# A change to a kernel

A Trainium2 kernel in Tile for eight cores. Each change is traced through the code before it is run; then its result is given, and at the end why.

## The inputs

From the reference program:

~~~python
kernel_name = 'mk_sandwich_d1_jaxref_r4_6f7050'
~~~

The reference program's inputs, by name, type and shape, before any split over the cores:

~~~text
L0_attn_x: bfloat16 [2, 2048, 256]
L0_attn_w_qkv: bfloat16 [256, 768]
L0_attn_w_proj: bfloat16 [256, 256]
L0_attn_q_gamma: bfloat16 [16]
L0_attn_q_beta: bfloat16 [16]
L0_attn_k_gamma: bfloat16 [16]
L0_attn_k_beta: bfloat16 [16]
L0_ffn_router_w: bfloat16 [8, 256]
L0_ffn_experts_bias: bfloat16 [8]
L0_ffn_w1: bfloat16 [8, 256, 512]
L0_ffn_w3: bfloat16 [8, 256, 512]
L0_ffn_w2: bfloat16 [8, 512, 256]
L0_ffn_sw1: bfloat16 [1, 256, 512]
L0_ffn_sw3: bfloat16 [1, 256, 512]
L0_ffn_sw2: bfloat16 [1, 512, 256]
~~~

## The kernel

This version passes the check below.

~~~python
import concourse.bass as bass
import concourse.tile as tile
from concourse import mybir
from concourse.masks import make_identity
from collections import defaultdict
from contextlib import ExitStack
from types import GeneratorType
F32 = mybir.dt.float32
BF = mybir.dt.bfloat16
HF = mybir.dt.float16
U32 = mybir.dt.uint32
I32 = mybir.dt.int32
ALU = mybir.AluOpType
ACTF = mybir.ActivationFunctionType
AX = mybir.AxisListType
ET = mybir.EngineType
EPS = 1e-5
P = 128
NB = 4
NT = 16
H = 16
D = 16
C = 256
E = 9
HID = 512
RSQRT_MAGIC = float(0x5F3759DF)
DONE = object()
SAFE = 80.0
def input_shard_spec():
    return {"L0_attn_x": ("core_a", None, None)}
def kernel(tc, ins, outs):
    nc = tc.nc
    out = outs[0]
    x = ins["L0_attn_x"]
    V, S, G, PE, SY = nc.vector, nc.scalar, nc.gpsimd, nc.tensor, nc.sync
    with ExitStack() as ctx:
        const = ctx.enter_context(tc.sbuf_pool(name="const", bufs=1))
        work = ctx.enter_context(tc.sbuf_pool(name="work", bufs=2))
        small = ctx.enter_context(tc.sbuf_pool(name="small", bufs=4))
        ptp = ctx.enter_context(tc.sbuf_pool(name="ptp", bufs=4))
        pss = ctx.enter_context(tc.psum_pool(name="pss", bufs=2))
        psa = ctx.enter_context(tc.psum_pool(name="psa", bufs=1))
        psx = ctx.enter_context(tc.psum_pool(name="psx", bufs=3))
        pid = SY.partition_id()
        gq = const.tile([P, D], BF, name="gq")
        bq = const.tile([P, D], BF, name="bq")
        gk = const.tile([P, D], BF, name="gk")
        wqkv = const.tile([P, 2, 768], BF, name="wqkv")
        S.dma_start(out=gq[:], in_=ins["L0_attn_q_gamma"][:].partition_broadcast(P))
        S.dma_start(out=bq[:], in_=ins["L0_attn_q_beta"][:].partition_broadcast(P))
        S.dma_start(out=gk[:], in_=ins["L0_attn_k_gamma"][:].partition_broadcast(P))
        S.dma_start(out=wqkv[:], in_=ins["L0_attn_w_qkv"][:, :].rearrange("(c p) n -> p c n", p=P))
        xt = const.tile([P, NT, C], BF, name="xt")
        for j in range(4):
            off = ((pid + j) % 4) * 512
            SY.dma_start(out=xt[:, 4 * j:4 * j + 4], in_=x[0, bass.ds(off, 512), :].rearrange("(p n) d -> p n d", n=4))
        ident = const.tile([P, P], BF, name="ident")
        make_identity(nc, ident[:])
        cmo = const.tile([P, P], BF, name="cmo")
        cmd = const.tile([P, P], BF, name="cmd")
        G.memset(cmo[:], -1.0 / C)
        G.tensor_tensor(cmd[:], ident[:], cmo[:], ALU.add)
        identh = const.tile([P, P], HF, name="identh")
        KT = const.tile([P, 4, 2048], HF, name="KT")
        QT = const.tile([P, 4, 4, 512], HF, name="QT")
        VA = const.tile([P, NT, H, D + 1], HF, name="VA")
        shift = const.tile([P, NB, H], HF, name="shift")
        kaug = [const.tile([P, H, 32], HF, name=f"kaug{i}") for i in range(6)]
        qaug = const.tile([P, H, 32], HF, name="qaug")
        nhalf = const.tile([P, 1], F32, name="nhalf")
        G.memset(nhalf[:], -0.5)
        for t in kaug + [qaug]:
            G.memset(t[:].bitcast(U32), 0)
        for t in kaug:
            G.memset(t[:, :, D], 1.0)
        rsx = const.tile([P, NT], F32, name="rsx")
        G.memset(QT[:, 2].bitcast(U32), 0)
        G.memset(QT[:, 3].bitcast(U32), 0)
        G.memset(VA[:, :, :, D], 1.0)
        iota8 = const.tile([P, 8], F32, name="iota8")
        G.iota(iota8[:], [[1, 8]], base=0, channel_multiplier=0, allow_small_or_imprecise_dtypes=True)
        ebias = const.tile([P, 8], BF, name="ebias")
        rw = const.tile([8, C], BF, name="rw")
        rwT = const.tile([P, 2, 8], HF, name="rwT")
        wp = const.tile([P, 2, C], BF, name="wp")
        w1 = const.tile([P, E, 2, HID], BF, name="w1")
        w3 = const.tile([P, E, 2, HID], BF, name="w3")
        w2 = const.tile([P, E, 4, C], BF, name="w2")
        SY.dma_start(out=wp[:], in_=ins["L0_attn_w_proj"][:, :].rearrange("(c p) n -> p c n", p=P))
        SY.dma_start(out=ebias[:], in_=ins["L0_ffn_experts_bias"][:].partition_broadcast(P))
        SY.dma_start(out=rw[:], in_=ins["L0_ffn_router_w"][:, :])
        for e in [8] + list(range(8)):
            if e == 8:
                a, b, c = ins["L0_ffn_sw1"][0, :, :], ins["L0_ffn_sw3"][0, :, :], ins["L0_ffn_sw2"][0, :, :]
            else:
                a, b, c = ins["L0_ffn_w1"][e, :, :], ins["L0_ffn_w3"][e, :, :], ins["L0_ffn_w2"][e, :, :]
            SY.dma_start(out=w1[:, e], in_=a.rearrange("(c p) h -> p c h", p=P))
            SY.dma_start(out=w3[:, e], in_=b.rearrange("(c p) h -> p c h", p=P))
            SY.dma_start(out=w2[:, e], in_=c.rearrange("(k p) d -> p k d", p=P))
        wcs = {k: const.tile([P, 2, 768], HF, name=k + "wc") for k in ("", "f")}
        pf = [""]
        def wmm(ps, lo, off=0):
            for m in range(2):
                for k in range(2):
                    PE.matmul(ps[:, m, off:off + 256], lhsT=cmd[:] if k == m else cmo[:], rhs=wqkv[:, k, lo:lo + 256],
                              start=k == 0, stop=k == 1)
        def centre(ps, lo, off):
            wc = wcs[pf[0]]
            src = ps[:, :, off:off + 256].rearrange("p c (h d) -> p c h d", d=D)
            mw = small.tile([P, 2, H], F32, name="mw")
            V.tensor_reduce(mw[:], src, AX.X, ALU.add)
            for c in range(2):
                V.scalar_tensor_tensor(wc[:, c, lo:lo + 256].rearrange("p (h d) -> p h d", d=D),
                                       mw[:, c].unsqueeze(2).broadcast_to([P, H, D]), -1.0 / D, src[:, c],
                                       ALU.mult, ALU.add)
        qab = const.tile([P, 2, D], F32, name="qab")
        qa, qb = qab[:, 0, :], qab[:, 1, :]
        flag = const.tile([P, 1], I32, name="flag")
        def q_affine():
            V.scalar_tensor_tensor(qa, gq[:], 0.25, gk[:], ALU.mult, ALU.mult)
            V.scalar_tensor_tensor(qb, bq[:], 0.25, gk[:], ALU.mult, ALU.mult)
            am = small.tile([P, 2], F32, name="am")
            V.tensor_reduce(am[:], qab[:], AX.X, ALU.max, apply_absolute_value=True)
            V.tensor_scalar(flag[:], am[:, 0:1], am[:, 1:2], SAFE / 32.0, ALU.add, ALU.is_gt)
            mb = small.tile([P, 1], F32, name="mb")
            V.tensor_scalar(mb[:], am[:, 0:1], am[:, 1:2], -16.0, ALU.add, ALU.mult)
            V.tensor_copy(shift[:].rearrange("p n h -> p (n h)"), mb[:].broadcast_to([P, NB * H]))
        def rsqrt(dst, v, shape):
            y = small.tile(shape, F32, name="ry")
            V.tensor_scalar(y[:].bitcast(I32), v.bitcast(I32), -0.5, RSQRT_MAGIC, ALU.mult, ALU.add)
            yield
            for it in range(2):
                a = small.tile(shape, F32, name="ra")
                V.scalar_tensor_tensor(a[:], y[:], -0.5, y[:], ALU.mult, ALU.mult)
                yield
                V.tensor_tensor(a[:], a[:], v, ALU.mult)
                yield
                last, y = y, None if it else small.tile(shape, F32, name="ry")
                V.scalar_tensor_tensor(dst if it else y[:], a[:], 1.5, last[:], ALU.add, ALU.mult)
                yield
        def stats(src, dst):
            finish(stats_steps(src, dst))
        def stats_steps(src, dst):
            k = len(src)
            mv = small.tile([P, k, 2], F32, name=f"xmv{k}")
            for i, t in enumerate(src):
                st = small.tile([P, 6], F32, name="st")
                V.bn_stats(st[:], t)
                yield
                V.bn_aggr(mv[:, i, :], st[:])
                yield
            ve = small.tile([P, k], F32, name=f"xve{k}")
            V.tensor_scalar(ve[:], mv[:, :, 1], EPS, None, ALU.add)
            G.tensor_tensor(dst, ve[:], nhalf[:].broadcast_to([P, k]), ALU.pow)
        def xstats(tb, k):
            stats([xt[:, tb + i, :] for i in range(k)], rsx[:, tb:tb + k])
        def xstats_act(tb, k):
            mv = small.tile([P, 2, k], F32, name="amv")
            for i in range(k):
                junk = work.tile([P, C], F32, name="junk")
                S.activation(junk[:], xt[:, tb + i, :], ACTF.Copy, scale=-1.0 / C, accum_out=mv[:, 0, i:i + 1])
            yield
            for i in range(k):
                junk = work.tile([P, C], F32, name="junk")
                S.activation(junk[:], xt[:, tb + i, :], ACTF.Square, bias=mv[:, 0, i:i + 1], accum_out=mv[:, 1, i:i + 1])
            yield
            ve = small.tile([P, k], F32, name="ave")
            V.tensor_scalar(ve[:], mv[:, 1, :], 1.0 / C, EPS, ALU.mult, ALU.add)
            G.tensor_tensor(rsx[:, tb:tb + k], ve[:], nhalf[:].broadcast_to([P, k]), ALU.pow)
        xTs, kin, kss, kau = {}, {}, {}, {}
        def xtrans(px, src):
            for i, t in enumerate(src):
                for c in range(2):
                    PE.transpose(px[:, c, i, :], t[:, c * P:(c + 1) * P], ident[:])
        def stA(pr, pool=psx, tag="x"):
            px = pool.tile([P, 2, 2, P], BF, name=tag)
            xtrans(px, [xt[:, 2 * pr + i, :] for i in range(2)])
            if pr < 2:
                xT = const.tile([P, 2, 2, P], BF, name=f"xTo{pr}")
            else:
                xT = work.tile([P, 2, 2, P], BF, name="xT", bufs=4)
            xTs[pr] = xT
            yield
            (S.copy if pr == 0 else V.tensor_copy)(xT[:], px[:])
        def kv(pr, i):
            t = psx.tile([P, 512], F32, name="x")
            for c in range(2):
                PE.matmul(t[:], lhsT=xTs[pr][:, c, i, :], rhs=wcs[""][:, c, 256:768], start=c == 0, stop=c == 1)
            return t
        def evac_kv(pr, i, t, k_only=False):
            if i == 0:
                kin[pr] = work.tile([P, 2, C], HF, name="kin", bufs=3)
            rs = rsx[:, 2 * pr + i:2 * pr + i + 1]
            S.activation(kin[pr][:, i, :], t[:, :C], ACTF.Copy, scale=rs)
            if not k_only:
                evac_v(pr, i, t)
        def evac_v(pr, i, t):
            rs = rsx[:, 2 * pr + i:2 * pr + i + 1]
            S.activation(VA[:, 2 * pr + i, :, :D], t[:, C:].rearrange("p (h d) -> p h d", d=D), ACTF.Copy, scale=rs)
        def ksum(pr, i):
            if i == 0:
                kss[pr] = small.tile([P, 2, H], F32, name="kss")
            sq = work.tile([P, C], HF, name=pf[0] + "sq", bufs=3)
            G.tensor_tensor(sq[:], kin[pr][:, i, :], kin[pr][:, i, :], ALU.mult)
            yield
            V.tensor_reduce(kss[pr][:, i, :], sq[:].rearrange("p (h d) -> p h d", d=D), AX.X, ALU.add)
        def stB(pr, i, first=G):
            t = kv(pr, i)
            yield
            evac_kv(pr, i, t)
            yield from ksum(pr, i)
            if i == 1:
                knorm(pr, first)
        def kslot(pr):
            return kaug[:2] if pf[0] else kaug[2 * (pr % 3):2 * (pr % 3) + 2]
        def kscale(eng, pr, i, rs):
            eng.tensor_tensor(kau[pr][i][:, :, :D], kin[pr][:, i, :].rearrange("p (h d) -> p h d", d=D),
                              rs.unsqueeze(2).broadcast_to([P, H, D]), ALU.mult)
        def knorm(pr, first=G):
            finish(knorm_steps(pr, first))
        def knorm_steps(pr, first=G):
            kau[pr] = kslot(pr)
            v = small.tile([P, 2, H], F32, name="kv")
            V.tensor_scalar(v[:], kss[pr][:], 1.0 / D, EPS, ALU.mult, ALU.add)
            rs = small.tile([P, 2, H], F32, name="krs")
            yield
            yield from rsqrt(rs[:], v[:], [P, 2, H])
            for i in range(2):
                kscale(G if i else first, pr, i, rs[:, i, :])
        def stC(pr, blocks=(0, 1), dst=None):
            pt = psx.tile([P, 4, len(blocks), P], HF, name="x")
            for k, i in enumerate(blocks):
                for g in range(4):
                    PE.transpose(pt[:, g, k, :], kau[pr][i][:, 4 * g:4 * g + 4, :].rearrange("p h d -> p (h d)"), identh[:])
            if dst is None:
                lo = (2 * pr + blocks[0]) * P
                dst = KT[:, :, lo:lo + len(blocks) * P]
            return V.tensor_copy(dst.rearrange("p g (i t) -> p g i t", t=P), pt[:])
        def qmm(xT):
            pq = psx.tile([P, 512], F32, name="x")
            for c in range(2):
                PE.matmul(pq[:, :C], lhsT=xT[:, c, :], rhs=wcs[pf[0]][:, c, :256], start=c == 0, stop=c == 1)
            return pq
        def qscale(rs, pq, rq, sh):
            q1 = work.tile([P, H, D], F32, name=pf[0] + "q1")
            V.scalar_tensor_tensor(q1[:], pq[:, :C].rearrange("p (h d) -> p h d", d=D), rs,
                                   qa.unsqueeze(1).broadcast_to([P, H, D]), ALU.mult, ALU.mult)
            yield
            V.tensor_tensor(q1[:], q1[:], rq.unsqueeze(2).broadcast_to([P, H, D]), ALU.mult)
            V.tensor_tensor(qaug[:, :, :D], q1[:], qb.unsqueeze(1).broadcast_to([P, H, D]), ALU.add)
            if sh is not None:
                V.tensor_copy(qaug[:, :, D], sh)
        def stQ(xT, rs, sh):
            pq = qmm(xT)
            yield
            sq = work.tile([P, C], F32, name=pf[0] + "sqq")
            S.activation(sq[:], pq[:, :C], ACTF.Square, scale=rs)
            rq = small.tile([P, H], F32, name="rq")
            sc = qscale(rs, pq, rq[:], sh)
            next(sc)
            ss = small.tile([P, H], F32, name="ssq")
            V.tensor_reduce(ss[:], sq[:].rearrange("p (h d) -> p h d", d=D), AX.X, ALU.add)
            vq = small.tile([P, H], F32, name="vq")
            V.tensor_scalar(vq[:], ss[:], 1.0 / D, EPS, ALU.mult, ALU.add)
            finish(rsqrt(rq[:], vq[:], [P, H]))
            finish(sc)
        def stQn(n):
            return stQ(xTs[n // 2][:, :, n % 2, :], rsx[:, n:n + 1], shift[:, n, :])
        def stQT(cols, gs=slice(0, 4)):
            pt = psx.tile([P, 4, P], HF, name="x")
            for g in range(gs.start, gs.stop):
                PE.transpose(pt[:, g, :], qaug[:, 4 * g:4 * g + 4, :].rearrange("p h d -> p (h d)"), identh[:])
            for r in range(4):
                rows = slice(32 * r, 32 * r + 32)
                V.tensor_copy(QT[rows, r, gs, cols], pt[rows, gs])
        def finish(gen):
            for _ in gen or ():
                pass
        avs, pts = {}, {}
        def tiled(i):
            return i >= 32 and i % 32 >= 12
        def qk(i):
            n, tb, p = i // 32, (i // 2) % 16, i % 2
            s = pss.tile([P, 1024], F32, name="s")
            if not tiled(i):
                for b in range(2):
                    PE.matmul(s[:, b * 512:(b + 1) * 512], lhsT=KT[:, 2 * p + b, tb * P:(tb + 1) * P],
                              rhs=QT[:, :, 2 * p + b, n * P:(n + 1) * P], start=True, stop=True)
                return s
            for g in range(4):
                for b in range(2):
                    r = 2 * p + b
                    PE.matmul(s[:, b * 512 + g * P:b * 512 + (g + 1) * P],
                              lhsT=KT[32 * r:32 * r + 32, g, tb * P:(tb + 1) * P],
                              rhs=QT[32 * r:32 * r + 32, r, g, n * P:(n + 1) * P], start=True, stop=True)
            return s
        def av(i):
            pt = pts.pop(i)
            n, tb, p = i // 32, (i // 2) % 16, i % 2
            if i % 32 == 0:
                avs[n] = psa.tile([P, H, D + 1], F32, name="av")
            a = avs[n]
            for k in range(8):
                h = 4 * (k % 4) + 2 * p + k // 4 if tiled(i) else 8 * p + k
                PE.matmul(a[:, h, :], lhsT=pt[:, k * P:(k + 1) * P], rhs=VA[:, tb, h, :],
                          start=(i % 32 == 0 and k == 0), stop=(tb == NT - 1), skip_group_check=True)
        def ln_stats(src):
            st = small.tile([P, 6], F32, name="lst")
            V.bn_stats(st[:], src)
            mv = small.tile([P, 2], F32, name="lmv")
            V.bn_aggr(mv[:], st[:])
            ve = small.tile([P, 1], F32, name="ve")
            V.tensor_scalar(ve[:], mv[:, 1:2], EPS, None, ALU.add)
            rs = small.tile([P, 1], F32, name="lrs")
            G.tensor_tensor(rs[:], ve[:], nhalf[:], ALU.pow)
            return mv, rs
        blk = defaultdict(dict)
        def h_out(n):
            B, a = blk[n], avs[n]
            rec = small.tile([P, H], F32, name="rec")
            V.reciprocal(rec[:], a[:, :, D])
            B["o"] = work.tile([P, H, D], HF, name="o")
            V.tensor_tensor(B["o"][:], a[:, :, :D], rec[:].unsqueeze(2).broadcast_to([P, H, D]), ALU.mult)
        def h_oT(n):
            B = blk[n]
            po = psx.tile([P, 2, P], HF, name="x")
            for c in range(2):
                PE.transpose(po[:, c, :], B["o"][:, 8 * c:8 * c + 8, :].rearrange("p h d -> p (h d)"), identh[:])
            B["oT"] = work.tile([P, 2, P], HF, name="oT")
            V.tensor_copy(B["oT"][:], po[:])
        def h_proj(n):
            B = blk[n]
            pp = psx.tile([P, 512], F32, name="x")
            for c in range(2):
                PE.matmul(pp[:, :C], lhsT=B["oT"][:, c, :], rhs=wp[:, c, :], start=c == 0, stop=c == 1)
            mv, rs = ln_stats(pp[:, :C])
            t = work.tile([P, C], F32, name="t")
            V.tensor_scalar(t[:], pp[:, :C], mv[:, 0:1], rs[:], ALU.subtract, ALU.mult)
            x1 = work.tile([P, C], F32, name="x1", bufs=3)
            V.tensor_tensor(x1[:], t[:], xt[:, n, :], ALU.add)
            mv, rs = ln_stats(x1[:])
            xn = work.tile([P, C], HF, name="xn")
            V.tensor_scalar(xn[:], x1[:], mv[:, 0:1], rs[:], ALU.subtract, ALU.mult)
            B["x1"], B["xn"] = x1, xn
        def h_xT(n):
            B = blk[n]
            px = psx.tile([P, 2, P], HF, name="x")
            for c in range(2):
                PE.transpose(px[:, c, :], B["xn"][:, c * P:(c + 1) * P], identh[:])
            B["xT"] = work.tile([P, 2, P], HF, name="x2T")
            V.tensor_copy(B["xT"][:], px[:])
        def h_router(n):
            B = blk[n]
            pl = psx.tile([P, 512], F32, name="x")
            for i in range(2):
                PE.matmul(pl[:, :8], lhsT=B["xT"][:, i, :], rhs=rwT[:, i, :], start=i == 0, stop=i == 1)
            lg = small.tile([P, 8], F32, name="lg")
            V.tensor_tensor(lg[:], pl[:, :8], ebias[:], ALU.add)
            mx = small.tile([P, 8], F32, name="mx")
            V.max(mx[:], lg[:])
            ix = small.tile([P, 8], U32, name="ix")
            V.max_index(ix[:], mx[:], lg[:])
            dl = small.tile([P, 1], F32, name="dl")
            V.tensor_tensor(dl[:], mx[:, 0:1], mx[:, 1:2], ALU.subtract)
            ixf = small.tile([P, 2], F32, name="ixf")
            V.tensor_copy(ixf[:], ix[:, 0:2])
            B["dl"], B["ixf"] = dl, ixf
        def h_weights(n):
            B = blk[n]
            th0 = small.tile([P, 1], F32, name="th0")
            S.activation(th0[:], B["dl"][:], ACTF.Tanh, scale=0.5)
            wa = small.tile([P, 1], F32, name="wa")
            V.tensor_scalar(wa[:], th0[:], 1.0, 0.25, ALU.add, ALU.mult)
            wb = small.tile([P, 1], F32, name="wb")
            V.tensor_scalar(wb[:], wa[:], -1.0, 0.5, ALU.mult, ALU.add)
            cw1 = small.tile([P, 8], F32, name="cw1")
            V.tensor_scalar(cw1[:], iota8[:], B["ixf"][:, 0:1], wa[:], ALU.is_equal, ALU.mult)
            cw2 = small.tile([P, 8], F32, name="cw2")
            V.tensor_scalar(cw2[:], iota8[:], B["ixf"][:, 1:2], wb[:], ALU.is_equal, ALU.mult)
            B["cw"] = small.tile([P, 8], F32, name="cw")
            V.tensor_tensor(B["cw"][:], cw1[:], cw2[:], ALU.add)
        order = [8] + list(range(8))
        def m_half(n, ei, half, silu):
            B, e = blk[n], order[ei]
            gu = psx.tile([P, 2, 2, P], F32, name="x")
            for wi, w in enumerate((w1, w3)):
                for k in range(2):
                    hb = 2 * half + k
                    for c in range(2):
                        PE.matmul(gu[:, wi, k, :], lhsT=w[:, e, c, hb * P:(hb + 1) * P], rhs=B["xT"][:, c, :],
                                  start=c == 0, stop=c == 1)
            yield
            if half == 0:
                B["h", ei] = work.tile([P, 4, P], BF, name="h", bufs=3)
            h = B["h", ei][:, 2 * half:2 * half + 2, :]
            th = work.tile([P, 2, P], F32, name="th", bufs=3)
            if silu:
                S.activation(th[:], gu[:, 0], ACTF.Silu)
                V.scalar_tensor_tensor(h, th[:], 2.0, gu[:, 1], ALU.mult, ALU.mult)
            else:
                S.activation(th[:], gu[:, 0], ACTF.Tanh, scale=0.5)
                sg = work.tile([P, 2, P], F32, name="sg", bufs=3)
                V.scalar_tensor_tensor(sg[:], th[:], 1.0, gu[:, 0], ALU.add, ALU.mult)
                V.tensor_tensor(h, sg[:], gu[:, 1], ALU.mult)
        def m_down(n, ei):
            B, e = blk[n], order[ei]
            h = B.pop(("h", ei))
            py = psx.tile([P, 512], F32, name="x")
            for k in range(4):
                PE.matmul(py[:, :C], lhsT=h[:, k, :], rhs=w2[:, e, k, :], start=k == 0, stop=k == 3)
            if ei == 0:
                B["acc"] = work.tile([P, C], F32, name="acc")
                V.tensor_scalar(B["acc"][:], py[:, :C], 0.5, None, ALU.mult)
            else:
                V.scalar_tensor_tensor(B["acc"][:], py[:, :C], B["cw"][:, e:e + 1], B["acc"][:], ALU.mult, ALU.add)
        def m_final(n):
            B = blk[n]
            mv, rs = ln_stats(B["acc"][:])
            t = work.tile([P, C], F32, name="t")
            V.tensor_scalar(t[:], B["acc"][:], mv[:, 0:1], rs[:], ALU.subtract, ALU.mult)
            mine = work.tile([P, C], BF, name="mine")
            V.tensor_tensor(mine[:], t[:], B["x1"][:], ALU.add)
            every = work.tile([P, 8, C], BF, name="every", bufs=2)
            with tc.collective(replica_groups=[list(range(8))], shared_outs=[every[:]], sems=1) as cc:
                (recv,) = cc.sems
                cc.remote_dma_broadcast_einops(every[:], mine[:], remote_sem=recv, repeat="R p f -> S p R f")
                cc.wait_inc(recv, 16, acquire=[every[:]])
            SY.dma_start(out=out[:, :, :].flatten().rearrange("(r p n d) -> n p r d", r=8, p=P, n=4)[n], in_=every[:])
        def router_w():
            prw = psx.tile([P, 2, 8], BF, name="x")
            for c in range(2):
                PE.transpose(prw[:, c, :], rw[:, c * P:(c + 1) * P], ident[:8, :8])
            V.tensor_copy(rwT[:], prw[:])
        def true_max():
            pf[0] = "f"
            ps = pss.tile([P, 2, 512], F32, name="s")
            for lo in (256, 0):
                wmm(ps, lo, lo)
                centre(ps, lo, lo)
            with tc.For_i(0, 8, 1) as j:
                xj = xt[:, bass.ds(j * 2, 2), :]
                rs = small.tile([P, 2], F32, name="frs")
                stats([xj[:, i, :] for i in range(2)], rs[:])
                px = psx.tile([P, 2, 2, P], BF, name="x")
                xtrans(px, [xj[:, i, :] for i in range(2)])
                xT = work.tile([P, 2, 2, P], BF, name="fxT")
                V.tensor_copy(xT[:], px[:])
                kin["f"] = work.tile([P, 2, C], HF, name="fkin")
                for i in range(2):
                    t = psx.tile([P, 512], F32, name="x")
                    for c in range(2):
                        PE.matmul(t[:, :C], lhsT=xT[:, c, i, :], rhs=wcs["f"][:, c, 256:512], start=c == 0, stop=c == 1)
                    S.activation(kin["f"][:, i, :], t[:, :C], ACTF.Copy, scale=rs[:, i:i + 1])
                    finish(ksum("f", i))
                knorm("f")
                stC("f", dst=KT[:, :, bass.ds(j * (2 * P), 2 * P)])
            with tc.For_i(0, NB, 1) as n:
                xn = xt[:, bass.ds(n, 1), :]
                rs = small.tile([P, 1], F32, name="frs1")
                stats([xn[:, 0, :]], rs[:])
                px = psx.tile([P, 2, 1, P], BF, name="x")
                xtrans(px, [xn[:, 0, :]])
                xT = work.tile([P, 2, P], BF, name="fxT1")
                V.tensor_copy(xT[:], px[:, :, 0, :])
                zero = small.tile([P, H], F32, name="zero")
                V.memset(zero[:], 0.0)
                finish(stQ(xT, rs[:], zero[:]))
                stQT(slice(0, P))
                mxs = small.tile([P, H, 2], F32, name="mxs")
                for h in range(H):
                    g, r = h // 4, h % 4
                    for c in range(2):
                        s = pss.tile([P, 1024], F32, name="s")
                        for k in range(2):
                            lo = c * 1024 + k * 512
                            PE.matmul(s[:, k * 512:(k + 1) * 512], lhsT=QT[32 * r:32 * r + 32, r, g, :P],
                                      rhs=KT[32 * r:32 * r + 32, g, lo:lo + 512], start=True, stop=True)
                        V.tensor_reduce(mxs[:, h, c:c + 1], s[:], AX.X, ALU.max)
                mx1 = small.tile([P, H], F32, name="mx1")
                V.tensor_reduce(mx1[:], mxs[:], AX.X, ALU.max)
                V.tensor_scalar(shift[:, bass.ds(n, 1), :].rearrange("p n h -> p (n h)"), mx1[:], -1.0, None, ALU.mult)
            pf[0] = ""
            for d in (kin, kss, kau):
                d.clear()
        total = NB * 32
        with tc.manual_schedule(engines={ET.PE, ET.Activation, ET.DVE}):
            zero = const.tile([P, 512], HF, name="zero")
            V.memset(zero[:].bitcast(U32), 0)
            idle = psa.tile([P, 512], F32, name="av")
            def busy(k):
                for _ in range(k):
                    PE.matmul(idle[:], lhsT=zero[:, :P], rhs=zero[:], start=True, stop=True)
            V.tensor_copy(identh[:], ident[:])
            for r in range(2):
                V.memset(QT[:, r].bitcast(U32), 0)
            warm = const.tile([P, 1], F32, name="warm")
            S.activation(warm[:], nhalf[:], ACTF.Sqrt, scale=-1.0)
            q_affine()
            busy(10)
            far = nc.values_load(flag[0:1, 0:1], engines=(ET.PE, ET.Activation, ET.DVE, ET.Pool, ET.SP), min_val=0, max_val=1)
            with tc.If(far > 0):
                true_max()
            wk, wv, wq = [psx.tile([P, 2, 256], F32, name="x") for _ in range(3)]
            a0 = stA(0, pss, "s")
            wmm(wk, 256)
            next(a0)
            wmm(wv, 512)
            wmm(wq, 0)
            busy(2)
            xstats(0, 2)
            s1 = xstats_act(2, 2)
            finish(a0)
            next(s1)
            S.copy(wcs[""][:, :, 512:], wv[:])
            next(s1)
            centre(wk, 256, 0)
            k0, k1 = kv(0, 0), kv(0, 1)
            centre(wq, 0, 0)
            pq = qmm(xTs[0][:, :, 0, :])
            p12 = pss.tile([P, 2, 2, 2, P], BF, name="s")
            for pr in (1, 2):
                xtrans(p12[:, pr - 1], [xt[:, 2 * pr + i, :] for i in range(2)])
            finish(s1)
            xTs[1] = const.tile([P, 2, 2, P], BF, name="xTo1")
            xTs[2] = work.tile([P, 2, 2, P], BF, name="xT", bufs=4)
            sq0 = work.tile([P, 3, C], F32, name="sq0", bufs=1)
            ss0 = small.tile([P, 3, H], F32, name="ss0")
            v0 = small.tile([P, 3, H], F32, name="v0")
            rs0 = small.tile([P, 3, H], F32, name="rs0")
            for i, t in enumerate((k0, k1, pq)):
                S.activation(sq0[:, i, :], t[:, :C], ACTF.Square, scale=rsx[:, i % 2:i % 2 + 1])
            evac_kv(0, 0, k0)
            evac_kv(0, 1, k1, True)
            for i in range(2):
                V.tensor_reduce(ss0[:, i, :], sq0[:, i, :].rearrange("p (h d) -> p h d", d=D), AX.X, ALU.add)
            sc = qscale(rsx[:, 0:1], pq, rs0[:, 2, :], None)
            next(sc)
            V.tensor_reduce(ss0[:, 2, :], sq0[:, 2, :].rearrange("p (h d) -> p h d", d=D), AX.X, ALU.add)
            V.tensor_scalar(v0[:], ss0[:], 1.0 / D, EPS, ALU.mult, ALU.add)
            S.activation(v0[:], v0[:], ACTF.Sqrt)
            V.tensor_copy(xTs[1][:], p12[:, 0])
            evac_v(0, 1, k1)
            S.activation(warm[:], nhalf[:], ACTF.Exp)
            b1 = pss.tile([P, 2, 512], F32, name="s")
            busy(3)
            for i in range(2):
                for c in range(2):
                    PE.matmul(b1[:, i, :], lhsT=xTs[1][:, c, i, :], rhs=wcs[""][:, c, 256:768], start=c == 0, stop=c == 1)
            busy(1)
            V.reciprocal(rs0[:], v0[:])
            kau[0] = kslot(0)
            kscale(G, 0, 1, rs0[:, 1, :])
            kscale(V, 0, 0, rs0[:, 0, :])
            V.tensor_copy(qaug[:, :, D], shift[:, 0, :])
            finish(sc)
            V.tensor_copy(xTs[2][:], p12[:, 1])
            stC(0, (0,))
            stQT(slice(0, P), slice(0, 2))
            stC(0, (1,))
            stQT(slice(0, P), slice(2, 4))
            evac_kv(1, 0, b1[:, 0, :])
            evac_kv(1, 1, b1[:, 1, :])
            busy(2)
            nxt = [qk(0)]
            side = defaultdict(list)
            def at(step, f, *a):
                side[step].append(lambda: f(*a))
            q0, q1 = ksum(1, 0), ksum(1, 1)
            next(q0)
            next(q1)
            finish(q0)
            finish(q1)
            xs, kn = stats_steps([xt[:, 4 + i, :] for i in range(2)], rsx[:, 4:6]), knorm_steps(1, V)
            for _ in range(8):
                next(kn, None)
                next(xs, None)
            finish(kn)
            finish(xs)
            posts = []
            at(1, stB, 2, 0)
            at(2, stB, 2, 1, V)
            at(1, stA, 3)
            at(2, stC, 1)
            at(1, xstats, 6, 2)
            at(3, stB, 3, 0)
            at(4, stB, 3, 1, V)
            at(4, xstats, 8, 2)
            at(8, xstats, 10, 2)
            at(5, stC, 2)
            at(10, xstats, 12, 2)
            at(14, xstats, 14, 2)
            for m in range(4, 8):
                at(4 * m - 13 - (m > 4), stA, m)
                at(4 * m - 10 - (m > 4), stB, m, 0)
                at(4 * m - 9 - (m > 4), stB, m, 1)
            for m in range(3, 8):
                at(4 * m - 4, stC, m)
            at(27, router_w)
            for n, st in ((1, 24), (2, 48), (3, 80)):
                at(st, stQn, n)
                at(st + 5, stQT, slice(n * P, (n + 1) * P))
            end = 0
            for n in range(NB):
                b = 32 * (n + 1)
                at(b, h_out, n)
                at(b + 1, h_oT, n)
                at(b + 2, h_proj, n)
                at(b + 8, h_xT, n)
                at(b + 9, h_router, n)
                at(b + 11, h_weights, n)
                if n < NB - 2:
                    halves = [b + 10 + k * 32 // 18 for k in range(18)]
                elif n == NB - 2:
                    halves = [b + 10 + 2 * k for k in range(11)] + list(range(b + 32, b + 39))
                else:
                    halves = [b + 10 + k for k in range(18)]
                for k, st in enumerate(halves):
                    at(st, m_half, n, k // 2, k % 2, st >= total)
                    if k % 2 == 1:
                        at(st + 3, m_down, n, k // 2)
                at(halves[-1] + 4, m_final, n)
                end = max(end, halves[-1] + 5)
            ready, posts = [], [posts]
            def steps(lo, hi):
                for i in range(lo, hi):
                    if i < total:
                        s_cur = nxt[0]
                        if i + 1 < total:
                            nxt[0] = qk(i + 1)
                        pts[i] = ptp.tile([P, 1024], BF, name="pt")
                        S.activation(pts[i][:], s_cur[:], ACTF.Exp)
                    posts[0] = [g for g in posts[0] if next(g, DONE) is not DONE]
                    while ready and (ready[0] % 32 or i >= ready[0] + 2):
                        av(ready.pop(0))
                    if i < total:
                        ready.append(i)
                        if i == total - 1:
                            while ready:
                                av(ready.pop(0))
                    for f in side[i]:
                        g = f()
                        if isinstance(g, GeneratorType):
                            next(g)
                            posts[0].append(g)
            steps(0, 30)
        with tc.manual_schedule(engines={ET.PE, ET.Activation}):
            steps(30, end)
~~~

## The check

Each version is built for the chip and then run in the instruction-level simulator with its race detector on. The run must end, and the outputs must be finite and agree with the reference within bounds. A version can fail by a data race, a semaphore race, a deadlock, NaN or inf, wrong values, a read of memory that it has not written, or a refusal by the build. The simulator fills memory that was never written with NaN and refuses most reads of bytes that still belong to an earlier tile. Tile gives a tile its slot at its first write; tiles of one tag take their slots in the order in which the code first writes them, while other ready work may be reordered; a deadlock over slots is found when the kernel is built.

## Change 1, to the kernel above

~~~diff
--- before.py
+++ after.py
@@ -309,10 +309,8 @@
             V.bn_stats(st[:], src)
             mv = small.tile([P, 2], F32, name="lmv")
             V.bn_aggr(mv[:], st[:])
-            ve = small.tile([P, 1], F32, name="ve")
-            V.tensor_scalar(ve[:], mv[:, 1:2], EPS, None, ALU.add)
             rs = small.tile([P, 1], F32, name="lrs")
-            G.tensor_tensor(rs[:], ve[:], nhalf[:], ALU.pow)
+            G.tensor_scalar(rs[:], mv[:, 1:2], EPS, -0.5, ALU.add, ALU.pow)
             return mv, rs
         blk = defaultdict(dict)
         def h_out(n):
@@ -335,10 +333,12 @@
                 PE.matmul(pp[:, :C], lhsT=B["oT"][:, c, :], rhs=wp[:, c, :], start=c == 0, stop=c == 1)
             mv, rs = ln_stats(pp[:, :C])
             t = work.tile([P, C], F32, name="t")
-            V.tensor_scalar(t[:], pp[:, :C], mv[:, 0:1], rs[:], ALU.subtract, ALU.mult)
+            V.tensor_scalar(t[:], pp[:, :C], mv[:, 0:1], None, ALU.subtract)
+            yield
             x1 = work.tile([P, C], F32, name="x1", bufs=3)
-            V.tensor_tensor(x1[:], t[:], xt[:, n, :], ALU.add)
+            V.scalar_tensor_tensor(x1[:], t[:], rs[:], xt[:, n, :], ALU.mult, ALU.add)
             mv, rs = ln_stats(x1[:])
+            yield
             xn = work.tile([P, C], HF, name="xn")
             V.tensor_scalar(xn[:], x1[:], mv[:, 0:1], rs[:], ALU.subtract, ALU.mult)
             B["x1"], B["xn"] = x1, xn
@@ -380,6 +380,7 @@
             B["cw"] = small.tile([P, 8], F32, name="cw")
             V.tensor_tensor(B["cw"][:], cw1[:], cw2[:], ALU.add)
         order = [8] + list(range(8))
+        KEEP = 13
         def m_half(n, ei, half, silu):
             B, e = blk[n], order[ei]
             gu = psx.tile([P, 2, 2, P], F32, name="x")
@@ -402,24 +403,32 @@
                 sg = work.tile([P, 2, P], F32, name="sg", bufs=3)
                 V.scalar_tensor_tensor(sg[:], th[:], 1.0, gu[:, 0], ALU.add, ALU.mult)
                 V.tensor_tensor(h, sg[:], gu[:, 1], ALU.mult)
-        def m_down(n, ei):
+        def m_down(n, ei, pool=psx, tag="x", helped=False):
             B, e = blk[n], order[ei]
             h = B.pop(("h", ei))
-            py = psx.tile([P, 512], F32, name="x")
+            py = pool.tile([P, 512], F32, name=tag)
             for k in range(4):
                 PE.matmul(py[:, :C], lhsT=h[:, k, :], rhs=w2[:, e, k, :], start=k == 0, stop=k == 3)
             if ei == 0:
                 B["acc"] = work.tile([P, C], F32, name="acc")
-                V.tensor_scalar(B["acc"][:], py[:, :C], 0.5, None, ALU.mult)
+                if helped:
+                    S.activation(B["acc"][:], py[:, :C], ACTF.Copy, scale=0.5)
+                else:
+                    V.tensor_scalar(B["acc"][:], py[:, :C], 0.5, None, ALU.mult)
+            elif helped:
+                y = work.tile([P, C], F32, name="y", bufs=2)
+                S.activation(y[:], py[:, :C], ACTF.Copy, scale=B["cw"][:, e:e + 1])
+                G.tensor_tensor(B["acc"][:], B["acc"][:], y[:], ALU.add)
             else:
                 V.scalar_tensor_tensor(B["acc"][:], py[:, :C], B["cw"][:, e:e + 1], B["acc"][:], ALU.mult, ALU.add)
         def m_final(n):
             B = blk[n]
             mv, rs = ln_stats(B["acc"][:])
             t = work.tile([P, C], F32, name="t")
-            V.tensor_scalar(t[:], B["acc"][:], mv[:, 0:1], rs[:], ALU.subtract, ALU.mult)
+            V.tensor_scalar(t[:], B["acc"][:], mv[:, 0:1], None, ALU.subtract)
+            yield
             mine = work.tile([P, C], BF, name="mine")
-            V.tensor_tensor(mine[:], t[:], B["x1"][:], ALU.add)
+            V.scalar_tensor_tensor(mine[:], t[:], rs[:], B["x1"][:], ALU.mult, ALU.add)
             every = work.tile([P, 8, C], BF, name="every", bufs=2)
             with tc.collective(replica_groups=[list(range(8))], shared_outs=[every[:]], sems=1) as cc:
                 (recv,) = cc.sems
@@ -600,7 +609,7 @@
                 at(st, stQn, n)
                 at(st + 5, stQT, slice(n * P, (n + 1) * P))
             end = 0
-            for n in range(NB):
+            for n in range(NB - 1):
                 b = 32 * (n + 1)
                 at(b, h_out, n)
                 at(b + 1, h_oT, n)
@@ -610,16 +619,13 @@
                 at(b + 11, h_weights, n)
                 if n < NB - 2:
                     halves = [b + 10 + k * 32 // 18 for k in range(18)]
-                elif n == NB - 2:
-                    halves = [b + 10 + 2 * k for k in range(11)] + list(range(b + 32, b + 39))
+                    at(halves[-1] + 4, m_final, n)
                 else:
-                    halves = [b + 10 + k for k in range(18)]
+                    halves = [b + 10 + k * 21 // KEEP for k in range(KEEP)]
                 for k, st in enumerate(halves):
-                    at(st, m_half, n, k // 2, k % 2, st >= total)
+                    at(st, m_half, n, k // 2, k % 2, False)
                     if k % 2 == 1:
                         at(st + 3, m_down, n, k // 2)
-                at(halves[-1] + 4, m_final, n)
-                end = max(end, halves[-1] + 5)
             ready, posts = [], [posts]
             def steps(lo, hi):
                 for i in range(lo, hi):
@@ -644,4 +650,59 @@
                             posts[0].append(g)
             steps(0, 30)
         with tc.manual_schedule(engines={ET.PE, ET.Activation}):
-            steps(30, end)
+            steps(30, total)
+        with tc.manual_schedule(engines={ET.PE, ET.Activation, ET.DVE}):
+            for i in range(total, total + 4):
+                for g in posts[0]:
+                    finish(g)
+                posts[0] = []
+                for f in side.pop(i, ()):
+                    f()
+            n, m = NB - 1, NB - 2
+            halves = {}
+            def start(n, k):
+                halves[n, k] = g = m_half(n, k // 2, k % 2, True)
+                next(g)
+            def done(n, k):
+                finish(halves.pop((n, k)))
+            def down(n, ei, helped=True):
+                m_down(n, ei, pss, "s", helped)
+            start(m, 13)
+            h_out(n)
+            start(m, 14)
+            done(m, 13)
+            h_oT(n)
+            proj = h_proj(n)
+            next(proj)
+            done(m, 14)
+            down(m, 6)
+            start(m, 15)
+            next(proj)
+            start(m, 16)
+            done(m, 15)
+            finish(proj)
+            down(m, 7)
+            start(m, 17)
+            done(m, 16)
+            h_xT(n)
+            start(n, 0)
+            done(m, 17)
+            start(n, 1)
+            h_router(n)
+            down(m, 8)
+            done(n, 0)
+            h_weights(n)
+            start(n, 2)
+            last = None
+            for k in range(1, 18):
+                done(n, k)
+                if k + 2 < 18:
+                    start(n, k + 2)
+                if k % 2 == 1:
+                    down(n, k // 2, k < 15)
+                if k == 5:
+                    last = m_final(m)
+                    next(last)
+                if k == 6:
+                    finish(last)
+            finish(m_final(n))
~~~

### Trace

1. Hunks in order.
 - `ln_stats`: tag "ve" goes; one `G.tensor_scalar` replaces a V add and a G pow.
 - `h_proj`: becomes a generator with two yields; `rs` moves into the `x1` instruction.
 - `KEEP = 13`.
 - `m_down`: takes pool and tag; a helped path uses ScalarE, GpSimd and a new work tag "y" (bufs=2).
 - `m_final`: generator with one yield.
 - Schedule: loop to `NB - 1`; block 2 keeps 13 halves.
 - Tail: `steps(30, total)`, then a hand-written region with PE, Activation and DVE in manual order; down tiles go to `pss` tag "s".

2. Is the new pow legal and equal? `G.tensor_scalar(rs[:], mv[:, 1:2], EPS, -0.5, ALU.add, ALU.pow)` computes (var + EPS)^-0.5, as the pair did. All operands are SBUF F32, so the rule in the Trainium skill's PSUM page that GpSimd cannot touch PSUM is kept. GpSimd already runs `ALU.pow` in `stats_steps` as a tensor_tensor; the immediate form is new, and the Trainium skill does not say whether the builder takes it. Nothing printed refuses it.

3. Arithmetic of the moved scale. Old: t=(pp-mean)*rs, x1=t+xt. New: t=pp-mean, x1=t*rs+xt. `rs` is rebound by the second `ln_stats` only after the x1 line has used the first. `V.scalar_tensor_tensor` with a [P,1] F32 scalar matches `qscale`. The only PSUM input is pp in the subtract, a single-tensor read. `m_final` follows the same algebra, with `B["x1"]` as the added tensor. Equal up to rounding.

4. Does any caller drop a generator? Inside `steps`, a generator gets one `next` and joins `posts`. For block 0, h_proj starts at 34, advances at 35 and finishes at 36, where it sets B["x1"] and B["xn"]; h_xT reads at 40. Block 2: 98, 99, 100; h_xT at 104. m_final(0): halves end at 42+17*32//18=72, so it starts at 76 and finishes at 77. m_final(1): 104+4=108, finishing at 109. All lie below 128. In the tail `proj` is advanced by `next`, `next`, `finish`; `last` by `next`, `finish`; the final one by `finish`.

5. Block 2 halves are 106+k*21//13: k=0 at 106, k=6 at 106+9=115, k=12 at 106+19=125. Half 12 resumes at 126 and writes B["h",6]. Half 11 is at 123, so m_down for ei=5 runs at 126. The tail starts at half 13 with down 6, 7, 8. No half is lost or doubled. The drain over `side` 128..131 finds no entries: the latest are those at 126.

6. Tail halves of block 3: 0, 1, 2 start by hand; done 0 by hand; the loop runs done(k), start(k+2) for k=1..17. k=1 starts 3, k=9 starts 11, k=15 starts 17, k=16 and 17 start none. Odd k gives ei=0..8. `B["h", ei]` is created in the even half's second part, before the odd half reads it and before `down` pops it. The name `halves` is rebound to a dict, and no stored lambda reads the old list.

7. Can PSUM tag "x" (three slots) lock up? Count live tiles in code order, which is the manual order.
 - gu13: 1. gu14: 2. done 13: 1. po: 2, copied: 1. pp: 2, its last read is the subtract before the yield: 1. done 14: 0.
 - gu15, gu16: 2. done 15: 1. gu17: 2. done 16: 1. px: 2, then 1.
 - gu(3,0): 2. done(2,17): 1. gu(3,1): 2. pl: 3, then 2. done(3,0): 1. start(3,2): 2. The loop alternates 1 and 2.
 The maximum is 3. No write needs a release that comes later in the code. This closes.

8. Tag "s" (two slots): scores 126 and 127 are released by their Exp before the tail. Each py is read by the next ScalarE or VectorE instruction in its `m_down`. The slot is sized by [P,1024] F32, so a [P,512] tile fits and PSUM stays at 4+1+3=8 banks. Each group fills only columns :C of its own tile with start on k==0, so no other open group shares its bank.

9. Work tags.
 - acc (2): acc2 lives from 110 until m_final(2)'s subtract at k=5; acc1 was last read at 108; acc3 first writes at k=1 and takes acc1's slot.
 - x1 (3): at most x1(2) and x1(3) live in the tail.
 - h (3): h6, h7, h8 of block 2, then block 3 in turn; h6 is read by down before half 15 finishes. At most two live.
 - x2T (2): xT(2) and xT(3).
 - th (3): consumed at once. t (2): t for block 3, then m_final(2), then m_final(3), each read before the next.

10. Helped path. `S.activation(y[:], py[:, :C], ACTF.Copy, scale=B["cw"][:, e:e + 1])` uses a [P,1] scale with Copy, as `evac_v` does, reading PSUM on ScalarE. Who writes cw? For block 2, h_weights at 107. For block 3, `h_weights(n)` before the loop; the first cw reader is ei=1 at k=3. ei=0 takes the 0.5 branch and writes acc.
 `G.tensor_tensor(acc, acc, y, add)` is SBUF F32. Its order against the V update of ei=7 and the bn_stats comes from tracked accesses. The third y waits for the GpSimd add of the first, which needs only acc and y already written. No cycle.

11. Is GpSimd reading another core's partitions? The GPSIMD page warns of stale bytes only when a Pool instruction reads partitions that a different Q7 core wrote. The adds and the pow are elementwise on the same partitions, so consecutive adds into acc stay within each core.

12. Silu scaling: Silu gives 2*silu(g)*u; Tanh gives (tanh(g/2)+1)*g*u, the same value. The halves left in `steps` pass False, the tail True. Tanh in h_weights between Silus costs table loads at most.

13. Collective: the four run in the same code order on every core, m_final(2) at k=6 and m_final(3) last. `mine` is written whole before the broadcast; `every` alternates two slots. Its internals are not printed. Sends depend only on earlier work, so a wait for them is not circular.

14. Space: y adds 2048 bytes and "ve" frees a little. Tags counted roughly: const 128 KB, work 60 KB, ptp 8 KB, small 10 KB, about 201 KiB against 208. It fits, by more than 5 KiB.

15. Weighing: indices, slots, producers and algebra all close. The riskiest new access is the shared accumulator handed between VectorE and GpSimd, closed by tracked dependencies on `B["acc"][:]`. Remaining doubts are the immediate pow form on GpSimd and a collective inside a region with DVE in manual order. The forecast is a pass.

Verdict before the run: it passes the check (chance of passing: 80 in 100).

### Result

The version was refused by the build.

~~~text
AssertionError: tensor_scalar on nc.gpsimd: op0=add and op1=pow must each be one of bypass, add, subtract, mult, max, min, is_equal, is_gt, is_ge, is_le, is_lt, the Pool engine's TENSOR_SCALAR op set (neuron-cc: NCC_IXCG966 "Instruction engine check failed (Pool)"; a bit-vector op pair is a Vector-engine-only form there, NCC_IBIR766). not_equal and the bit-vector ops run on nc.vector.tensor_scalar; divide, pow, mod and abs_max on neither engine's tensor_scalar
~~~

## Trying a fix

The message refuses a `tensor_scalar` on `nc.gpsimd` with op0=add and op1=pow: pow is outside the Pool engine's listed TENSOR_SCALAR op set, and the text adds that neither engine's `tensor_scalar` takes it. One printed line has that pair: `G.tensor_scalar(rs[:], mv[:, 1:2], EPS, -0.5, ALU.add, ALU.pow)` in `ln_stats`, which change 1 put in place of an add and a pow. Step 2 left the immediate form as a doubt and took `stats_steps` as support, but that function uses `G.tensor_tensor` for its pow, as `xstats_act` does. A repair must take pow out of `tensor_scalar`. Moving the line to VectorE would not do. An add of `EPS` by `G.tensor_scalar`, then a `G.tensor_tensor` pow against `nhalf`, keeps the work on GpSimd as the change intended and needs no "ve" tile. No other printed `tensor_scalar` uses pow.

~~~diff
--- before.py
+++ after.py
@@ -311,5 +311,6 @@
             V.bn_aggr(mv[:], st[:])
             rs = small.tile([P, 1], F32, name="lrs")
-            G.tensor_scalar(rs[:], mv[:, 1:2], EPS, -0.5, ALU.add, ALU.pow)
+            G.tensor_scalar(rs[:], mv[:, 1:2], EPS, None, ALU.add)
+            G.tensor_tensor(rs[:], rs[:], nhalf[:], ALU.pow)
             return mv, rs
         blk = defaultdict(dict)
~~~

The add is in the set the message lists, and the tensor_tensor pow is the form that the passing kernel builds. Both instructions cover the same 128 partitions, so no Q7 core reads another core's output. No tile or byte is added. The new risk is the single-op form on GpSimd. The refusal came before the hand-written tail was checked, so a slot or schedule fault may still show there; the counts of tags "x" and "s" argue against one. Chance of passing: 85 in 100.

The patched version passed the check.

The run confirms that the split form passes the check, the single-op GpSimd add and the rest of change 1 included; the patched version was not run on a chip. The patch cures the fault: `pow` now goes through an instruction the build takes, and the addition stays off VectorE. It gives up the fusion, so `ln_stats` again has a separate add and power. The code shows no second place to mend.

## Why change 1 failed

Legality goes by instruction and engine together, and the rule comes from the build's message. The assertion turns on the op pair alone; slots, order and values play no part. `h_proj(0)`, at step 34, makes the first call of `ln_stats`, so likely the refusal arose there. Before the change, the -0.5 came from the tile `nhalf`, which kept the power out of the refused form.

On a chip. The build refuses this version, so no program exists and nothing reaches a chip.

The trace in hindsight. Step 2 went wrong. It reached the right line and noted that "the immediate form is new", then closed with "Nothing printed refuses it", which treats the absence of a rule as permission. It carried legality over from one instruction to another.

The passing kernel gave a warning. Every `ALU.pow` in it, in `stats_steps`, `xstats_act` and `ln_stats`, is a `G.tensor_tensor` that follows a separate `V.tensor_scalar` for `EPS`. That is evidence, not proof.

Step 15 named this form as a remaining doubt, yet ranked the shared accumulator above it. The patched version keeps that accumulator and passed, so the check found no fault there. Steps 4, 5 and 7 recount correctly.

To carry over. When a change moves or fuses an op into another instruction or onto another engine, check every op against the op set of that instruction on that engine. A `pow` that `G.tensor_tensor` accepts says nothing about `G.tensor_scalar`.
